# A change to a kernel

A Trainium2 kernel in raw Bass. Each change is traced through the code before it is run; then its result is given, and at the end why.

## The inputs

From the reference program:

~~~python
kernel_name = 'mk_seq_postln_d1_jaxref_r8_66d5f3'
~~~

The reference program's inputs, by name, type and shape:

~~~text
L0_attn_x: float32 [2, 2048, 128]
L0_attn_ln_gamma: float32 [128]
L0_attn_ln_beta: float32 [128]
L0_attn_in_proj_w: float32 [512, 128]
L0_attn_conv_w: float32 [256, 1, 4]
L0_attn_conv_b: float32 [256]
L0_attn_x_proj_w: float32 [96, 256]
L0_attn_dt_proj_w: float32 [256, 64]
L0_attn_dt_proj_b: float32 [256]
L0_attn_A_log: float32 [256, 16]
L0_attn_D: float32 [256]
L0_attn_out_proj_w: float32 [128, 256]
L0_ffn_Wg: float32 [128, 8]
L0_ffn_bg: float32 [8]
L0_ffn_W1: float32 [8, 128, 512]
L0_ffn_b1: float32 [8, 512]
L0_ffn_W2: float32 [8, 512, 128]
L0_ffn_b2: float32 [8, 128]
~~~

## The kernel

This version passes the check below. Parts that the changes do not touch are left out, as marked.

~~~python
from contextlib import ExitStack
import concourse.bass as bass
from concourse import mybir
ALU = mybir.AluOpType
ACT = mybir.ActivationFunctionType
BF16 = mybir.dt.bfloat16
F32 = mybir.dt.float32
U32 = mybir.dt.uint32
AX_X = mybir.AxisListType.X
P = 128
B, L, D = 2, 2048, 128
DI, N, RANK, TAPS = 256, 16, 64, 4
E, H = 8, 512
T = 512
UNITS = B * L // T
TT = T // P
HALVES = DI // P
# ... lines 18 to 20 left out
NTOK = B * L
MAXT = 2 * NTOK // P + E
# ... lines 23 to 25 left out
class Unit:
    def __init__(self, i, k):
        self.i, self.k, self.b = i, k, k % 2
    def value(self, per_unit, plus):
        fixed = per_unit * self.k + plus
        if self.i is None:
            return fixed
        assert fixed > 0
        return self.i * (2 * per_unit) + fixed
    def chunk(self, plus=0):
        c = self.k // 2 + plus
        return c if self.i is None else self.i + c
    def next(self):
        return Unit(self.i, self.k + 1)
    def prev(self):
        return Unit(self.i, self.k - 1)
class Tile:
    def __init__(self, i, k):
        self.i, self.k, self.ring = i, k, k % 4
    def value(self, plus, scale=1):
        fixed = scale * (self.k + plus)
        if self.i is None:
            return fixed
        assert fixed > 0
        return self.i * (4 * scale) + fixed
# ... lines 51 to 53 left out
    def at(self, size=1):
        fixed = self.k * size
        return bass.ds(fixed if self.i is None else self.i * (4 * size) + fixed, size)
    def back(self, lag):
        return Tile(self.i, self.k - lag)
def mamba_moe(nc, consts, spare_rows, spill, row_list, results, x, ln_gamma, ln_beta, in_proj_w, conv_w, conv_b, x_proj_w, dt_proj_w, dt_proj_b,
              A_log, Dskip, out_proj_w, Wg, bg, W1, b1, W2, b2, out):
    with ExitStack() as ctx:
        def sb(name, shape, dt=F32):
            return ctx.enter_context(nc.sbuf_tensor(name, shape, dt))
        def sem(name):
            return ctx.enter_context(nc.semaphore(name))
        def after(eng, semaphore, value):
            if isinstance(value, int) and value <= 0:
                return
            eng.wait_ge(semaphore, value)
        ident = sb("ident", [P, P])
        sel = sb("sel", [96, 4, P], BF16)
        fold = sb("fold", [P, 160])
        wtapT = sb("wtapT", [P, HALVES, TAPS, P])
        wzT = sb("wzT", [P, HALVES, P])
        woutT = sb("woutT", [P, HALVES, D])
        wxpT = sb("wxpT", [P, HALVES, RANK + 2 * N])
        wdtT = sb("wdtT", [RANK, HALVES, P])
        negA = sb("negA", [P, DI * N // P])
        aexp = sb("aexp", [P, DI * N // P])
        gam = sb("gam", [P, 1])
        bet = sb("bet", [P, 1])
        cw = sb("cw", [P, HALVES, TAPS])
        cb = sb("cb", [P, HALVES])
        dtb = sb("dtb", [P, HALVES])
        dsk = sb("dsk", [P, HALVES])
        wg_sb = sb("wg_sb", [P, E])
        bg_rep = sb("bg_rep", [P, E])
        before = sb("before", [P, P], BF16)
        ones = sb("ones", [P, P], BF16)
        w1_sb = sb("w1_sb", [P, E, H])
        w2_sb = sb("w2_sb", [P, E, HK, D])
# ... lines 92 to 97 left out
        xin = [sb(f"xin{b}", [P, TT, D]) for b in range(B)]
        hT = [sb(f"hT{b}", [P, T + TAPS - 1]) for b in range(B)]
        uc = [sb(f"uc{b}", [P, HALVES, T]) for b in range(B)]
        sz = [sb(f"sz{b}", [P, HALVES, T]) for b in range(B)]
        Brep = [sb(f"Brep{b}", [P, T]) for b in range(B)]
        Crep = [sb(f"Crep{b}", [P, T]) for b in range(B)]
        dparts = [sb(f"dparts{b}", [96, HALVES * 4, T], BF16) for b in range(B)]
        uparts = [sb(f"uparts{b}", [96, HALVES * 4, T], BF16) for b in range(B)]
        state = sb("state", [P, B, HALVES, 4, 4])
# ... lines 107 to 110 left out
        xdbl = sb("xdbl", [RANK + 2 * N, T])
        pre = sb("pre", [P, 4, T])
        t1, t2 = pre[:, 0:2, :], pre[:, 2:4, :]
        t3 = sb("t3", [P, HALVES, T])
# ... lines 115 to 129 left out
        yg = sb("yg", [P, HALVES, T])
# ... lines 131 to 162 left out
        region = sb("region", [P, MAXT])
        start = sb("start", [P, MAXT])
        expert = sb("expert", [P, MAXT])
        etab = sb("etab", [P, MAXT], U32)
        within = sb("within", [P, MAXT])
        lrow = sb("lrow", [P, MAXT])
        pick = sb("pick", [P, 3, MAXT])
        lists = sb("lists", [P, 3, P])
        dstf = sb("dstf", [P, MAXT])
        srcf = sb("srcf", [P, MAXT])
        fix1 = sb("fix1", [P, MAXT])
        fix2 = sb("fix2", [P, MAXT])
        dst_tab = sb("dst_tab", [P, MAXT], U32)
        src_tab = sb("src_tab", [P, MAXT], U32)
# ... lines 177 to 186 left out
        ycomb = decay[:].rearrange("p (b k) (t d) -> p b k t d", b=2, t=TT)
        xcomb = pre[:, 0:2, :].rearrange("p b (t d) -> p b t d", t=TT)
        total = t3[:].rearrange("p b (t d) -> p b t d", t=TT)
# ... lines 190 to 198 stand in the diff
        s_w = sem("weights_loaded")
        s_w2 = sem("gate_weights_and_constants_loaded")
        s_w3 = sem("expert_weights_loaded")
        s_k = sem("pool_constants")
# ... lines 203 to 205 left out
        s_negA = sem("negA_done")
        s_zero = sem("dve_constants")
        s_x = [sem(f"x_loaded{b}") for b in range(B)]
        s_parts = [sem(f"parts_loaded{b}") for b in range(B)]
        s_rep = [sem(f"bc_loaded{b}") for b in range(B)]
        s_xr = sem("xres_loaded")
        s_sp = sem("sync_steps")
        s_out = sem("out_stored")
        s_spill = sem("xn_spilled")
        s_list = sem("list_filled_with_spare_rows")
        s_zres = sem("results_zeroed")
        s_pos = sem("list_places")
        s_scat = [sem(f"rows_listed{b}") for b in range(B)]
        s_plan = sem("plan_steps")
# ... lines 220 to 246 left out
        s_fd = sem("front_bank_drained")
# ... lines 248 to 250 left out
        s_e = sem("e_done")
        s_1pe = sem("one_plus_e")
# ... lines 253 to 264 left out
        s_ex = sem("decay_done")
        s_bu = sem("inflow_done")
        s_sc = sem("scan_done")
        s_st = sem("state_kept")
        s_hc = sem("hc_done")
        s_y = sem("y_added")
        s_yd = sem("y_skip_added")
        s_yg = sem("y_gated")
        s_mf = sem("m_bank_filled")
        s_md = sem("m_bank_drained")
        s_res = sem("residual_done")
        s_cst = sem("ln1_stats")
        s_cag = sem("ln1_aggr")
        s_cve = sem("ln1_veps")
# ... lines 279 to 283 left out
        s_fs2 = sem("ln2_stats")
        s_fa2 = sem("ln2_aggr")
        s_fv2 = sem("ln2_veps")
        s_fr2 = sem("ln2_rstd")
        s_fin = sem("fin_done")
# ... lines 289 to 293 left out
        AHEAD = 12
        def tile_steps(eng, step):
            for n in range(AHEAD):
                step(Tile(None, n), lambda lag, n=n: n >= lag)
            with eng.Fori(0, (MAXT - AHEAD) // 4) as i:
                for k in range(4):
                    step(Tile(i, AHEAD + k), lambda lag: True)
            for n in range(MAXT, MAXT + 7):
# ... lines 302 to 304 left out
        def _(sp):
            def passed(semaphore, value):
                after(sp, semaphore, value)
                sp.sem_inc(s_sp, 1)
# ... lines 309 to 340 left out
            for b in range(B):
                sp.dma_start(xin[b][:], x[b, 0:T, :].rearrange("(t p) d -> p t d", p=P)).then_inc(s_x[b], 16)
# ... lines 343 to 359 left out
            sp.wait_ge(s_k, 1)
# ... lines 361 to 381 left out
            sp.wait_ge(s_hc, 8 * UNITS)
            sp.wait_ge(s_st, 8 * UNITS)
            sp.dma_start(b1_rep, b1.rearrange("e h -> (e h)").partition_broadcast(P)).then_inc(s_bias, 16)
            sp.wait_ge(s_y, 8 * UNITS)
            sp.dma_start(b2_rep, b2.rearrange("e d -> (e d)").partition_broadcast(P)).then_inc(s_bias, 16)
            spill_xn(last)
            for b in range(B):
                sp.wait_ge(s_scat[b], 64 * UNITS + 16)
# ... lines 390 to 393 left out
            sp.wait_ge(s_spill, 16 * UNITS + 16)
            sp.wait_ge(s_lod, 2 * UNITS)
            def rows(u, plus=0):
                return bass.ds(plus + (T * u.k if u.i is None else u.i * (2 * T) + T * u.k), T)
            def load_sum(u):
# ... lines 399 to 401 left out
                if u.i is None and u.k == 0:
                    for s_ring in e_sc:
                        sp.wait_ge(s_ring, 4 * MAXT)
                for k in range(2):
                    sp.dma_start(ycomb[:, u.b, k],
                                 results[rows(u, NTOK * k), :].rearrange("(t p) d -> p t d", p=P)).then_inc(s_in, 16)
            def store(u):
                passed(s_fin, u.value(1, 1))
                sp.dma_start(out[u.b, bass.ds(u.chunk() * T, T), :].rearrange("(t p) d -> p t d", p=P),
# ... lines 411 to 423 stand in the diff
            def link(ins):
                chain[0] += 1
                ins.then_inc(s_k, 1)
                pool.wait_ge(s_k, chain[0])
            link(nc.gpsimd.memset(hc[:], 0.0))
            link(nc.gpsimd.memset(ident[:], 0.0))
            link(nc.gpsimd.affine_select(out=ident[:], in_=ident[:], compare_op=ALU.not_equal, fill=1.0, base=0,
# ... lines 431 to 448 left out
            def power(out_, in_, ready, value, done):
                pool.wait_ge(ready, value)
                nc.gpsimd.tensor_tensor(out_, in_, minus_half[:], ALU.pow).then_inc(done, 1)
            def times_c(u, q):
                pool.wait_ge(s_sc, u.value(32, 4 * q + 4))
                after(pool, s_y, u.value(8, q - 1))
                if q == 0:
                    pool.wait_ge(s_rep[u.b], u.chunk(1) * 256)
                nc.gpsimd.tensor_tensor(hc[:, q % 2], hs[:, q % 2],
                                        Crep[u.b][:].unsqueeze(1).broadcast_to([P, 4, T]),
                                        ALU.mult).then_inc(s_hc, 1)
            def low_delta(u):
                pool.wait_ge(s_r1, u.value(2, 1))
                pool.wait_ge(s_mid, u.value(2, 1))
                nc.gpsimd.tensor_tensor(dpart[2][:], t1[:], dpart[1][:], ALU.subtract).then_inc(s_lod, 2)
            def carry(n):
                return nc.gpsimd.tensor_tensor(carrier[:, n:n + 1], minus_half[:, 0:1], minus_half[:, 0:1], ALU.mult)
            def list_rows(u, t):
                if t == 0:
                    pool.wait_ge(s_pos, u.value(1, 1))
                    carry(8 + u.b)
                for k in range(2):
                    n = 2 * t + k
                    nc.gpsimd.indirect_dma_start(
                        out=row_list, out_offset=bass.IndirectOffsetOnAxis(ap=pos[u.b][:, n:n + 1], axis=0),
                        in_=ids[u.b][:, t, k:k + 1], in_offset=None).then_inc(s_scat[u.b], 16)
            def unit(u, has_prev, has_next):
                if has_prev:
                    times_c(u.prev(), 7)
                for q in range(QUADS - 1):
# ... lines 479 to 490 stand in the diff
                        list_rows(u.prev(), t)
            first, last = Unit(None, 0), Unit(None, UNITS - 1)
            for b in range(B):
                nc.gpsimd.dma_start(ids[b][:].rearrange("p t k -> p (t k)"), consts[:, K_AT[b]:K_AT[b + 1]])                    .then_inc(s_scat[b], 16)
            for n in (1, 2):
                power(rstd[:], veps[:], s_fve, n, s_frs)
# ... lines 497 to 500 left out
            with pool.Fori(0, (UNITS - 2) // 2) as i:
                for k in (1, 2):
                    unit(Unit(i, k), True, True)
            unit(last, True, False)
            times_c(last, 7)
            power(crstd[:], cveps[:], s_cve, UNITS, s_crs)
            for t in range(TT):
                list_rows(last, t)
            def gather(t):
                pool.wait_ge(e_si, t.value(1))
                after(pool, e_xT, t.value(-3))
                after(pool, e_cg, t.value(-3))
# ... lines 513 to 516 left out
            def scatter(t):
                pool.wait_ge(e_ob, t.value(1))
                pool.wait_ge(e_di, t.value(1))
                after(pool, e_cs, t.value(-3))
# ... lines 521 to 524 left out
            def step(n, runs):
                if runs(0):
                    gather(n)
                if runs(7):
                    scatter(n.back(7))
# ... lines 530 to 540 stand in the diff
            pe.wait_ge(s_tap, 8)
            for h in range(HALVES):
                for k in range(TAPS):
                    nc.tensor.transpose(bank[h][:, P * k:P * k + P], wtap_raw[:, h, k, :], ident[:])
            for h in range(HALVES):
                nc.tensor.transpose(bank[2][:, P * h:P * h + P], win_raw[:, 2 + h, :], ident[:])
                nc.tensor.transpose(bank[2][:, P * (2 + h):P * (3 + h)], wout_raw[:, P * h:P * h + P], ident[:])
            for h in range(HALVES):
                nc.tensor.transpose(bank[3][:, 96 * h:96 * h + 96], wxp_raw[:, P * h:P * h + P], ident[0:96, 0:96])
                nc.tensor.transpose(bank[3][0:RANK, 256 + P * h:256 + P * h + P], wdt_raw[:, h, :], ident[:])
            nc.tensor.transpose(bank[4][:, 0:32], alog_raw, ident[0:32, 0:32]).then_inc(s_pT, 1)
            pe.wait_ge(s_pe, 7)
            pe.wait_ge(s_k, 14)
            def front_bank(u, use):
                after(pe, s_fd, u.value(8, use - 1))
                return fbanks[use % 2]
            def xhat_T(u):
                o = front_bank(u, 0)
                pe.wait_ge(s_xh, u.value(1, 1))
# ... lines 560 to 572 stand in the diff
                nc.tensor.matmul(o[:], wzT[:, h, :], hT[u.b][:, TAPS - 1:]).then_inc(s_ff, 1)
            def proj_x(u):
                o = front_bank(u, 5)
                pe.wait_ge(s_silu, u.value(2, 2))
                for h in range(HALVES):
                    ins = nc.tensor.matmul(o[0:96, :], wxpT[:, h, :], uc[u.b][:, h, :], start=(h == 0), stop=(h == 1))
                ins.then_inc(s_ff, 1)
            def proj_dt(u, h):
                o = front_bank(u, 6 + h)
                pe.wait_ge(s_fd, u.value(8, 6))
                nc.tensor.matmul(o[:], wdtT[:, h, :], xdbl[0:RANK, :]).then_inc(s_ff, 1)
            def replicate_delta(u, g):
                if g == 0:
                    pe.wait_ge(s_parts[u.b], u.chunk(1) * 384)
                after(pe, s_ex, u.value(32, g - 1))
                nc.tensor.matmul(drep[g % 2][:], sel[:, g // 4 % 4, :], dparts[u.b][:, 4 * (g // 16) + g % 4, :])\
                    .then_inc(s_dr, 1)
            def replicate_du(u, g):
                after(pe, s_bu, u.value(32, g - 1))
                nc.tensor.matmul(urep[g % 2][:], sel[:, g // 4 % 4, :], uparts[u.b][:, 4 * (g // 16) + g % 4, :])\
                    .then_inc(s_ur, 1)
            def add_states(u, q, tiles):
                m = q % 4
                if 0 in tiles:
                    pe.wait_ge(s_hc, u.value(8, q + 1))
                    if m == 0:
                        after(pe, s_yd, u.value(2, q // 4))
                for j in tiles:
                    ins = nc.tensor.matmul(ybank[32 * j:32 * j + 32, :], fold[:, 32 * m:32 * m + 32], hc[:, q % 2, j, :],
                                           start=(m == 0), stop=(m == 3))
                if 3 in tiles:
                    ins.then_inc(s_y, 1)
            def m_bank(u, use):
                pe.wait_ge(s_md, u.value(4, MUSES.index(use) + 1))
                return mbank
            def out_proj(u, ts):
                if 0 in ts:
                    m_bank(u, "oproj")
                    pe.wait_ge(s_yg, u.value(2, 2))
                for t in ts:
                    for h in range(HALVES):
                        ins = nc.tensor.matmul(mbank[:, P * t:P * t + P], yg[:, h, P * t:P * t + P], woutT[:, h, :],
                                               start=(h == 0), stop=(h == 1))
                if TT - 1 in ts:
                    ins.then_inc(s_mf, 1)
            def xn_T(u):
                o = m_bank(u, "xnT")
                pe.wait_ge(s_xn, u.value(1, 1))
                for t in range(TT):
                    ins = nc.tensor.transpose(o[:, P * t:P * t + P], xn[:, t, :], ident[:])
# ... lines 623 to 637 left out
                ins.then_inc(s_mf, 1)
            def states_at(g):
                q, n = (g - 9) // 4, (g - 9) % 4
# ... lines 641 to 648 stand in the diff
                    16: xn_T, 18: logits, 21: ranks}
            def unit(u, has_prev, has_next):
                replicate_delta(u, 0)
                replicate_delta(u, 1)
                for g in range(4 * QUADS):
# ... lines 654 to 658 left out
                    elif has_prev:
                        q, tiles = states_at(g + 32)
                        add_states(u.prev(), q, tiles)
                    if has_next and g in front:
                        front[g](u.next())
                    if has_next and g in ahead2:
                        ahead2[g](u.next().next())
                    if has_prev and g in back:
                        back[g](u.prev())
            first, last = Unit(None, 0), Unit(None, UNITS - 1)
            for u in (first, first.next()):
                for g in sorted(ahead2):
                    ahead2[g](u)
                if u is first:
                    for g in sorted(front):
                        front[g](u)
            pe.wait_ge(s_w2, 48)
            unit(first, False, True)
            with pe.Fori(0, (UNITS - 2) // 2) as i:
                for k in (1, 2):
                    unit(Unit(i, k), True, True)
            unit(last, True, False)
            for g in range(9):
                q, tiles = states_at(g + 32)
                add_states(last, q, tiles)
            for g in sorted(back):
                back[g](last)
            pe.wait_ge(s_lists, 48)
            pe.wait_ge(s_plan, 12)
            for n in range(3):
                c = min(P, LC - P * n)
                ins = nc.tensor.matmul(mbank[:, 0:MAXT], lists[0:c, n, :], pick[0:c, n, :], start=(n == 0), stop=(n == 2))
            ins.then_inc(s_pick, 1)
            def x_T(t):
# ... lines 693 to 700 stand in the diff
                                 w1_sb[:].rearrange("p e h -> p (e h)")[:, bass.ds(e * H, H)]).then_inc(e_h, 1)
            def hidden_T(t):
                pe.wait_ge(e_hb, t.value(1))
                after(pe, e_ge, t.value(-1))
                for k in range(HK):
# ... lines 706 to 713 stand in the diff
                    ins = nc.tensor.matmul(o_banks[t.ring % 2][:, 0:D], hTs[:, t.ring % 2, P * k:P * k + P],
# ... lines 715 to 729 stand in the diff
        def _(act):
            act.wait_ge(s_pT, 1)
            for h in range(HALVES):
                nc.scalar.copy(wtapT[:, h].rearrange("p k c -> p (k c)"), bank[h][:]).then_inc(s_pe, 1)
# ... lines 734 to 740 left out
            def h_evac(u):
                nc.scalar.copy(hT[u.b][:, 0:TAPS - 1], hT[u.b][:, T:]).then_inc(s_carry, 1)
                act.wait_ge(s_carry, u.value(1, 1))
                filled(u, 0)
                nc.scalar.activation(hT[u.b][:, TAPS - 1:], fbanks[0][:], ACT.Identity, bias=bet[:], scale=gam[:])\
                    .then_inc(s_fd, 1)
            def u_evac(u, h):
                filled(u, 1 + h)
                after(act, s_lod, u.value(2, 0))
                after(act, s_lo, u.value(2, 0))
                nc.scalar.activation(pre[:, 2 * h, :], fbanks[(1 + h) % 2][:], ACT.Identity, bias=cb[:, h:h + 1]).then_inc(s_fd, 1)
            def z_evac(u, h):
                filled(u, 3 + h)
                nc.scalar.activation(pre[:, 2 * h + 1, :], fbanks[(3 + h) % 2][:], ACT.Copy).then_inc(s_fd, 1)
            def silus(u):
                act.wait_ge(s_fd, u.value(8, 5))
                after(act, s_yd, u.value(2, -2))
                after(act, s_yg, u.value(2, -2))
                nc.scalar.activation(uc[u.b][:], pre[:, 0:4:2, :], ACT.Silu).then_inc(s_silu, 1)
                nc.scalar.activation(sz[u.b][:], pre[:, 1:4:2, :], ACT.Silu).then_inc(s_silu, 1)
            def xdbl_evac(u):
                filled(u, 5)
                after(act, s_rep[1 - u.b], u.prev().chunk(1) * 256 if (u.i is not None or u.k) else 0)
                nc.scalar.copy(xdbl[:], fbanks[1][0:96, :]).then_inc(s_fd, 1)
            def dt_evac(u, h):
                filled(u, 6 + h)
                o = fbanks[h]
                nc.scalar.activation(t1[:, h, :], o[:], ACT.Abs, bias=dtb[:, h:h + 1]).then_inc(s_abs, 1)
                nc.scalar.activation(t4[:, h, :], o[:], ACT.Relu, bias=dtb[:, h:h + 1]).then_inc(s_fd, 1)
            def exponential(u):
                act.wait_ge(s_abs, u.value(2, 2))
                nc.scalar.activation(t1[:], t1[:], ACT.Exp, scale=-1.0).then_inc(s_e, 1)
            def logarithm(u):
                act.wait_ge(s_1pe, u.value(1, 1))
                nc.scalar.activation(t3[:], t2[:], ACT.Ln).then_inc(s_ln, 1)
            def hi_part(u, n):
                if n == 0:
                    after(act, s_parts[1 - u.b], u.prev().chunk(1) * 384 if (u.i is not None or u.k) else 0)
                act.wait_ge((s_delta, s_du)[n], u.value(1, 1))
                nc.scalar.copy((dpart, upart)[n][0][:], (t3, t4)[n][:]).then_inc(s_hi, 1)
            def mid_part(u, n):
                act.wait_ge(s_r1, u.value(2, n + 1))
                nc.scalar.copy((dpart, upart)[n][1][:], (t1, t2)[n][:]).then_inc(s_mid, 1)
            def decays(u, g):
                act.wait_ge(s_dr, u.value(32, g + 1))
                after(act, s_sc, u.value(32, g - 3))
# ... lines 787 to 794 left out
            front = {1: lambda u: u_evac(u, 0), 2: lambda u: u_evac(u, 1), 5: lambda u: z_evac(u, 0),
# ... lines 796 to 798 left out
            ahead2 = {20: h_evac}
            back = {18: xnT_evac, 22: gate_exp}
            def unit(u, has_prev, has_next):
# ... lines 802 to 815 left out
            act.wait_ge(s_negA, 1)
# ... lines 817 to 821 left out
            for g in sorted(back):
                back[g](last)
            def x_evac(t):
                act.wait_ge(e_xT, t.value(1))
                after(act, e_h, t.value(-1))
                nc.scalar.copy(xTs[:, t.ring % 2, :], xT_banks[t.ring % 2][:, 0:P]).then_inc(e_xe, 1)
            def gelu(t):
                act.wait_ge(e_hT, t.value(1))
                after(act, e_o, t.value(-1))
                nc.scalar.activation(hTs[:, t.ring % 2, :], hT_banks[t.ring % 2][:], ACT.Gelu).then_inc(e_ge, 1)
            def step(n, runs):
                if runs(3):
                    x_evac(n.back(3))
                if runs(5):
                    gelu(n.back(5))
            act.wait_ge(s_y, 8 * UNITS)
            tile_steps(act, step)
        @block.vector
        def _(dve):
            nc.vector.memset(state[:], 0.0).then_inc(s_zero, 1)
            for b in range(B):
                nc.vector.memset(hT[b][:, T:], 0.0).then_inc(s_zero, 1)
            dve.wait_ge(s_w, 16 * 11)
            for h in range(HALVES):
                for k in range(TAPS):
                    nc.vector.tensor_scalar(wtap_raw[:, h, k, :], win_raw[:, h, :], cw[:, h, k:k + 1], None,
                                            ALU.mult).then_inc(s_tap, 1)
            dve.wait_ge(s_pe, 7)
            nc.vector.tensor_scalar(negA[:], aexp[:], -1.0, None, ALU.mult).then_inc(s_negA, 1)
            def moments(u, src, st, mvar, ve, eps, s1, s2, s3):
                for t in range(TT):
                    ins = nc.vector.bn_stats(st[:, t, :], src[:, t, :])
                ins.then_inc(s1, 1)
                dve.wait_ge(s1, u.value(1, 1))
                nc.vector.tensor_copy(zero2[:], zero2[:])
                for t in range(TT):
                    ins = nc.vector.bn_aggr(mvar[:, t, :], st[:, t, :])
                ins.then_inc(s2, 1)
                dve.wait_ge(s2, u.value(1, 1))
                nc.vector.tensor_scalar(ve[:], mvar[:, :, 1], eps, None, ALU.add).then_inc(s3, 1)
            def normalise(u, dst, src, mvar, rs, ready, done):
                dve.wait_ge(ready, u.value(1, 1))
                for t in range(TT):
                    ins = nc.vector.tensor_scalar(dst[:, t, :], src[:, t, :], mvar[:, t, 0:1], rs[:, t:t + 1],
                                                  ALU.subtract, ALU.mult)
                ins.then_inc(done, 1)
            def front_stats(u):
                dve.wait_ge(s_x[u.b], u.chunk(1) * 16)
                moments(u, xin[u.b], bst, mv, veps, 1e-6, s_fst, s_fag, s_fve)
            def front_norm(u):
                after(dve, s_ff, u.value(8, -7))
                normalise(u, xhat, xin[u.b], mv, rstd, s_frs, s_xh)
            def one_plus_e(u):
                dve.wait_ge(s_e, u.value(1, 1))
                nc.vector.tensor_scalar(t2[:], t1[:], 1.0, None, ALU.add).then_inc(s_1pe, 1)
            def softplus(u):
                dve.wait_ge(s_ln, u.value(1, 1))
                nc.vector.scalar_tensor_tensor(t2[:], t2[:], 1.0, t1[:], ALU.subtract, ALU.subtract).then_inc(s_nc, 1)
                dve.wait_ge(s_nc, u.value(1, 1))
                nc.vector.tensor_tensor(t3[:], t3[:], t2[:], ALU.subtract).then_inc(s_l1p, 1)
                dve.wait_ge(s_l1p, u.value(2, 1))
                nc.vector.tensor_tensor(t3[:], t3[:], t1[:], ALU.min).then_inc(s_l1p, 1)
                dve.wait_ge(s_l1p, u.value(2, 2))
                nc.vector.tensor_tensor(t3[:], t3[:], t4[:], ALU.add).then_inc(s_delta, 1)
            def delta_u(u):
                dve.wait_ge(s_delta, u.value(1, 1))
                nc.vector.tensor_tensor(t4[:], t3[:], uc[u.b][:], ALU.mult).then_inc(s_du, 1)
            def rest(u, n):
                dve.wait_ge(s_hi, u.value(2, n + 1))
                dst, src, part = ((t1, t3, dpart), (t2, t4, upart))[n]
                nc.vector.tensor_tensor(dst[:], src[:], part[0][:], ALU.subtract).then_inc(s_r1, 1)
            def low_du(u):
                dve.wait_ge(s_r1, u.value(2, 2))
                dve.wait_ge(s_mid, u.value(2, 2))
                nc.vector.tensor_tensor(upart[2][:], t2[:], upart[1][:], ALU.subtract).then_inc(s_lo, 2)
            def inflows(u, g):
                dve.wait_ge(s_ur, u.value(32, g + 1))
                if g == 0:
                    dve.wait_ge(s_rep[u.b], u.chunk(1) * 256)
                after(dve, s_sc, u.value(32, g - 1))
                nc.vector.tensor_tensor(inflow[:, g % 2, :], urep[g % 2][:], Brep[u.b][:], ALU.mult).then_inc(s_bu, 1)
            def keep(u, q):
                dve.wait_ge(s_sc, u.value(32, 4 * q + 4))
                nc.vector.tensor_copy(state[:, u.b, q // 4, q % 4, :], hs[:, q % 2, :, T - 1]).then_inc(s_st, 1)
            def scan(u, g):
# ... lines 907 to 909 left out
                if j == 0:
                    after(dve, s_hc, u.value(8, q - 1))
                    after(dve, s_st, u.value(8, q - 1))
                nc.vector.tensor_tensor_scan(hs[:, q % 2, j, :], decay[:, j, :], inflow[:, g % 2, :],
                                             state[:, u.b, q // 4, q % 4, j:j + 1], ALU.mult, ALU.add).then_inc(s_sc, 1)
            def post(u, h):
                dve.wait_ge(s_y, u.value(8, 4 * h + 4))
                nc.vector.scalar_tensor_tensor(yg[:, h, :], uc[u.b][:, h, :], dsk[:, h:h + 1], ybank[:],
                                               ALU.mult, ALU.add).then_inc(s_yd, 1)
                dve.wait_ge(s_yd, u.value(2, h + 1))
                nc.vector.tensor_tensor(yg[:, h, :], yg[:, h, :], sz[u.b][:, h, :], ALU.mult).then_inc(s_yg, 1)
            def residual(u):
                dve.wait_ge(s_mf, u.value(4, 1))
                dve.wait_ge(s_xr, u.value(16, 16))
                nc.vector.scalar_tensor_tensor(res[:].rearrange("p t d -> p (t d)"),
                                               xres[:].rearrange("p t d -> p (t d)"), 2.0, mbank[:],
                                               ALU.mult, ALU.add).then_inc(s_md, 1)
                dve.wait_ge(s_md, u.value(4, 2))
                nc.vector.tensor_copy(zero2[:], res[:, 0, 0:1]).then_inc(s_res, 1)
                moments(u, res, cst, cmv, cveps, 1e-5, s_cst, s_cag, s_cve)
            def norm1(u):
                dve.wait_ge(s_spill, u.value(16, 16))
                normalise(u, xn, res, cmv, crstd, s_crs, s_xn)
            def at(u, n):
                return u.value(GATE, n)
            def gate(u):
                dve.wait_ge(s_mf, u.value(4, 3))
                nc.vector.tensor_tensor(lg[:], mbank[:, 0:TT * E].rearrange("p (t e) -> p t e", e=E),
                                        bg_rep[:].unsqueeze(1).broadcast_to([P, TT, E]), ALU.add).then_inc(s_md, 1)
# ... lines 939 to 943 left out
                dve.wait_ge(s_gate, at(u, 1))
# ... lines 945 to 949 left out
                dve.wait_ge(s_gate, at(u, 3))
                nc.vector.tensor_copy(topf[:], topi[:, :, 0:2]).then_inc(s_gate, 1)
                dve.wait_ge(s_gate, at(u, 4))
# ... lines 953 to 957 left out
                nc.vector.tensor_tensor(taken[:], oh[:, :, 0, :], oh[:, :, 1, :], ALU.add).then_inc(s_gate, 1)
            def place(u):
                dve.wait_ge(s_gex, u.value(1, 1))
                nc.vector.reduce_sum(esum[:], ex[:], AX_X).then_inc(s_gate, 1)
                dve.wait_ge(s_gate, at(u, 6))
                nc.vector.reciprocal(erec[:], esum[:]).then_inc(s_gate, 1)
                dve.wait_ge(s_gate, at(u, 7))
                w = 2 * TT
                here = bass.ds(w * u.k if u.i is None else u.i * (2 * w) + w * u.k, w)
                nc.vector.tensor_tensor(probs[:, here].rearrange("p (t k) -> p t k", k=2), ex[:, :, 0:2],
                                        erec[:].unsqueeze(2).broadcast_to([P, TT, 2]), ALU.mult).then_inc(s_gate, 1)
                dve.wait_ge(s_mf, u.value(4, 4))
                counts = mbank[:, 0:(TT + 1) * E].rearrange("p (t e) -> p t e", e=E)
                nc.vector.tensor_tensor(rank[:], counts[:, 0:TT, :], run[:].unsqueeze(1).broadcast_to([P, TT, E]),
                                        ALU.add).then_inc(s_gate, 1)
                dve.wait_ge(s_gate, at(u, 9))
                nc.vector.tensor_tensor(run[:], run[:], counts[:, TT, :], ALU.add).then_inc(s_md, 1)
                for k in range(2):
                    ins = nc.vector.tensor_tensor(masked[:, :, k, :], oh[:, :, k, :], rank[:], ALU.mult)
                ins.then_inc(s_gate, 1)
                dve.wait_ge(s_gate, at(u, 10))
                nc.vector.reduce_sum(posf[:].rearrange("p t k -> p (t k)"), masked[:].rearrange("p t k e -> p (t k) e"),
                                     AX_X).then_inc(s_gate, 1)
                dve.wait_ge(s_scat[u.b], u.chunk() * 128 + 16)
                nc.vector.tensor_scalar(ids[u.b][:], ids[u.b][:], 2.0 * T, None, ALU.add).then_inc(s_gate, 1)
                dve.wait_ge(s_gate, at(u, 11))
                nc.vector.tensor_copy(pos[u.b][:], posf[:].rearrange("p t k -> p (t k)")).then_inc(s_gate, 1)
                dve.wait_ge(s_gate, at(u, 13))
                dve.sem_inc(s_pos, 1)
            front = {17: one_plus_e, 19: softplus, 20: delta_u,
                     22: lambda u: rest(u, 0), 23: lambda u: rest(u, 1), 26: low_du}
            ahead2 = {7: front_stats, 14: front_norm}
            back = {6: lambda u: post(u, 1), 9: residual, 13: norm1, 17: gate, 21: place}
            def unit(u, has_prev, has_next):
                for g in range(4 * QUADS):
# ... lines 993 to 999 left out
                    if has_next and g in front:
                        front[g](u.next())
                    if has_next and g in ahead2:
                        ahead2[g](u.next().next())
                    if has_prev and g in back:
                        back[g](u.prev())
# ... lines 1006 to 1008 left out
            first, last = Unit(None, 0), Unit(None, UNITS - 1)
            nc.vector.memset(zero2[:], 0.0).then_inc(s_zero, 1)
# ... lines 1011 to 1017 stand in the diff
            front_norm(first.next())
            for g in sorted(front):
                front[g](first)
# ... lines 1021 to 1024 left out
            with dve.Fori(0, (UNITS - 2) // 2) as i:
                for k in (1, 2):
                    unit(Unit(i, k), True, True)
            unit(last, True, False)
            for g in sorted(back):
                back[g](last)
# ... lines 1031 to 1035 left out
            dve.wait_ge(s_md, 4 * UNITS + 1)
# ... lines 1037 to 1040 left out
            plan(nc.vector.tensor_tensor_scan(cum[:], one8, tiles[:],
                                              0.0, ALU.mult, ALU.add))
            cums = cum[:].unsqueeze(1).broadcast_to([P, MAXT, E])
# ... lines 1044 to 1062 left out
            def source(t):
                after(dve, e_g[t.ring], t.dmas(0))
                nc.vector.tensor_copy(src_now[:, t.ring:t.ring + 1], src_tab[:, t.at()]).then_inc(e_si, 1)
            def hidden_bias(t):
# ... lines 1067 to 1069 left out
                nc.vector.tensor_tensor(hbuf[:, t.ring % 2, :], h_banks[t.ring % 2][:], b1_rep[:, bass.ds(e * H, H)],
                                        ALU.add).then_inc(e_hb, 1)
            def output_bias(t):
                e = dve.value_load(etab[0:1, t.at()], min_val=0, max_val=E - 1)
                dve.wait_ge(e_o, t.value(1))
                after(dve, e_sc[t.ring], t.dmas(0))
                nc.vector.tensor_tensor(ybuf[:, t.ring, :], o_banks[t.ring % 2][:, 0:D], b2_rep[:, bass.ds(e * D, D)],
                                        ALU.add).then_inc(e_ob, 1)
                nc.vector.tensor_copy(dst_now[:, t.ring:t.ring + 1], dst_tab[:, t.at()]).then_inc(e_di, 1)
            def step(n, runs):
                if runs(0):
                    source(n)
                if runs(4):
                    hidden_bias(n.back(4))
                if runs(6):
                    output_bias(n.back(6))
            dve.wait_ge(s_bias, 32)
            tile_steps(dve, step)
            def add_experts(u):
                w = 2 * TT
                here = bass.ds(w * u.k if u.i is None else u.i * (2 * w) + w * u.k, w)
                nc.vector.tensor_copy(pcur[:, u.b].rearrange("p t k -> p (t k)"), probs[:, here]).then_inc(c_p, 1)
                dve.wait_ge(c_p, u.value(1, 1))
                dve.wait_ge(c_in[u.b], u.chunk(1) * 48)
                for k in range(2):
                    for t in range(TT):
                        ins = nc.vector.scalar_tensor_tensor(
                            total[:, u.b, t, :], ycomb[:, u.b, k, t, :], pcur[:, u.b, t, k:k + 1],
# ... lines 1098 to 1115 stand in the diff
        "L0_attn_out_proj_w", "L0_ffn_Wg", "L0_ffn_bg", "L0_ffn_W1", "L0_ffn_b1", "L0_ffn_W2", "L0_ffn_b2"]
K_PARTS = [2 * TT, 2 * TT, E, NTOK // P, MAXT, 3, E, E]
K_AT = [sum(K_PARTS[:n]) for n in range(len(K_PARTS) + 1)]
CONSTS = K_AT[-1]
def kernel(**inputs):
# ... lines 1121 to 1131 left out
    wide = [first_rows - 2 * T, first_rows - T, np.arange(E)[None] * NTOK + 0 * p, np.arange(NTOK // P)[None] * P + 0 * p,
            np.arange(MAXT)[None] + 0 * p, p + P * np.arange(3)[None], np.arange(E)[None] + 0 * p, 1 + 0 * p + np.zeros((1, E))]
# ... lines 1134 to 1145 left out
~~~

## The check

Each version is built for the chip and then run in the instruction-level simulator with its race detector on. The run must end, and the outputs must be finite and agree with the reference within bounds. A version can fail by a data race, a semaphore race, a deadlock, NaN or inf, wrong values, a read of memory that it has not written, or a refusal by the build. The simulator fills memory that was never written with NaN and refuses most reads of bytes that still belong to an earlier tile.

## Change 1, to the kernel above

~~~diff
--- before.py
+++ after.py
@@ -190,9 +190,9 @@
         final = t4[:].rearrange("p b (t d) -> p b t d", t=TT)
         pcur = sb("pcur", [P, 2, TT, 2])
         fst = sb("fst", [P, TT, 6])
-        fmv = sb("fmv", [P, TT, 2])
-        fveps = sb("fveps", [P, TT])
-        frstd = sb("frstd", [P, TT])
+        fmv = [sb(f"fmv{b}", [P, TT, 2]) for b in range(2)]
+        fveps = [sb(f"fveps{b}", [P, TT]) for b in range(2)]
+        frstd = [sb(f"frstd{b}", [P, TT]) for b in range(2)]
         bank = [ctx.enter_context(nc.psum_tensor(f"bank{i}", [P, 512], F32)) for i in range(8)]
         drep, urep, ybank, fbanks, mbank = bank[0:2], bank[2:4], bank[4], bank[5:7], bank[7]
         xT_banks, h_banks, hT_banks, o_banks = (bank[0], bank[7]), bank[1:3], bank[3:5], bank[5:7]
@@ -411,13 +411,13 @@
                              final[:, u.b]).then_inc(s_out, 16)
             load_sum(Unit(None, 0))
             load_sum(Unit(None, 1))
-            store(Unit(None, 0))
             with sp.Fori(0, (UNITS - 2) // 2) as i:
                 for k in (1, 2):
                     load_sum(Unit(i, k + 1))
-                    store(Unit(i, k))
+                    store(Unit(i, k - 1))
+            store(Unit(None, UNITS - 2))
             store(Unit(None, UNITS - 1))
-            sp.wait_ge(s_out, 16 * UNITS + 16)
+            sp.wait_ge(s_out, 16 * UNITS + 32)
         @block.gpsimd
         def _(pool):
             chain = [0]
@@ -479,12 +479,12 @@
                     if has_prev:
                         if q == 2:
                             power(crstd[:], cveps[:], s_cve, u.value(1, 0), s_crs)
-                        if q == 6:
-                            list_rows(u.prev(), 0)
                     if q == 2 and has_next:
                         power(rstd[:], veps[:], s_fve, u.value(1, 3), s_frs)
                     if q == 6 and has_next:
                         low_delta(u.next())
+                    if q == 6 and has_prev:
+                        list_rows(u.prev(), 0)
                     times_c(u, q)
                 if has_prev:
                     for t in range(1, TT):
@@ -530,11 +530,11 @@
             pool.wait_ge(s_spill, 16 * UNITS + 16)
             pool.wait_ge(s_y, 8 * UNITS)
             tile_steps(pool, step)
-            power(frstd[:], fveps[:], s_fv2, 1, s_fr2)
+            power(frstd[0][:], fveps[0][:], s_fv2, 1, s_fr2)
             with pool.Fori(0, (UNITS - 2) // 2) as i:
                 for k in (1, 2):
-                    power(frstd[:], fveps[:], s_fv2, Unit(i, k).value(1, 1), s_fr2)
-            power(frstd[:], fveps[:], s_fv2, UNITS, s_fr2)
+                    power(frstd[k % 2][:], fveps[k % 2][:], s_fv2, Unit(i, k).value(1, 1), s_fr2)
+            power(frstd[1][:], fveps[1][:], s_fv2, UNITS, s_fr2)
         @block.tensor
         def _(pe):
             pe.wait_ge(s_k, 3)
@@ -560,13 +560,15 @@
                 for t in range(TT):
                     ins = nc.tensor.transpose(o[:, P * t:P * t + P], xhat[:, t, :], ident[:])
                 ins.then_inc(s_ff, 1)
-            def conv_first(u):
-                pe.wait_ge(s_fd, u.value(8, 1))
-                conv_u(u, 0, 0)
-            def conv_u(u, h, k):
-                o = front_bank(u, 1 + h) if k == 0 else fbanks[(1 + h) % 2]
-                ins = nc.tensor.matmul(o[:], wtapT[:, h, k, :], hT[u.b][:, k:k + T], start=(k == 0), stop=(k == TAPS - 1))
-                if k == TAPS - 1:
+            def conv_u(u, h, taps):
+                o = fbanks[(1 + h) % 2]
+                if 0 in taps:
+                    front_bank(u, 1 + h)
+                    pe.wait_ge(s_fd, u.value(8, 1))
+                for k in taps:
+                    ins = nc.tensor.matmul(o[:], wtapT[:, h, k, :], hT[u.b][:, k:k + T],
+                                           start=(k == 0), stop=(k == TAPS - 1))
+                if TAPS - 1 in taps:
                     ins.then_inc(s_ff, 1)
             def proj_z(u, h):
                 o = front_bank(u, 3 + h)
@@ -641,8 +643,8 @@
                 if q % 4 == 3:
                     return q, ((0, 1), (2, 3), (), ())[n]
                 return q, (n,)
-            ahead2 = {21 + 4 * h + k: (lambda u, h=h, k=k: conv_u(u, h, k)) for h in range(HALVES) for k in range(TAPS)}
-            ahead2.update({17: xhat_T, 21: conv_first})
+            ahead2 = {17: xhat_T, 21: lambda u: conv_u(u, 0, (0, 1)), 22: lambda u: conv_u(u, 0, (2, 3)),
+                      23: lambda u: conv_u(u, 1, (0, 1)), 24: lambda u: conv_u(u, 1, (2, 3))}
             front = {2: lambda u: proj_z(u, 0), 3: lambda u: proj_z(u, 1), 13: proj_x,
                      15: lambda u: proj_dt(u, 0), 16: lambda u: proj_dt(u, 1)}
             back = {9: lambda u: out_proj(u, (0, 1)), 10: lambda u: out_proj(u, (2, 3)),
@@ -693,8 +695,7 @@
                 pe.wait_ge(e_g[t.ring], t.dmas(1))
                 after(pe, e_xe, t.value(-1))
                 nc.tensor.transpose(xT_banks[t.ring % 2][:, 0:P], xg[:, t.ring, :], ident[:]).then_inc(e_xT, 1)
-            def hidden(t):
-                e = pe.value_load(etab[0:1, t.at()], min_val=0, max_val=E - 1)
+            def hidden(t, e):
                 pe.wait_ge(e_xe, t.value(1))
                 after(pe, e_hb, t.value(-1))
                 nc.tensor.matmul(h_banks[t.ring % 2][:], xTs[:, t.ring % 2, :],
@@ -706,8 +707,7 @@
                     ins = nc.tensor.transpose(hT_banks[t.ring % 2][:, P * k:P * k + P],
                                               hbuf[:, t.ring % 2, P * k:P * k + P], ident[:])
                 ins.then_inc(e_hT, 1)
-            def output(t):
-                e = pe.value_load(etab[0:1, t.at()], min_val=0, max_val=E - 1)
+            def output(t, e):
                 pe.wait_ge(e_ge, t.value(1))
                 after(pe, e_ob, t.value(-1))
                 for k in range(HK):
@@ -715,15 +715,28 @@
                                            w2_sb[:].rearrange("p e k d -> p (e k d)")[:, bass.ds(e * (HK * D) + k * D, D)],
                                            start=(k == 0), stop=(k == HK - 1))
                 ins.then_inc(e_o, 1)
+            def expert_of(t):
+                return pe.value_load(etab[0:1, t.at()], min_val=0, max_val=E - 1)
+            known = {}
             def step(n, runs):
+                if n.i is not None and n.k == AHEAD:
+                    known.clear()
+                if n.i is None and n.k >= MAXT:
+                    known.clear()
+                if runs(4):
+                    known[n.k - 4] = expert_of(n.back(4))
+                e_h_now = known.get(n.k - 4)
+                if runs(6) and n.k - 6 not in known:
+                    known[n.k - 6] = expert_of(n.back(6))
+                e_o_now = known.get(n.k - 6)
                 if runs(3):
                     x_T(n.back(3))
                 if runs(4):
-                    hidden(n.back(4))
+                    hidden(n.back(4), e_h_now)
                 if runs(5):
                     hidden_T(n.back(5))
                 if runs(6):
-                    output(n.back(6))
+                    output(n.back(6), e_o_now)
             pe.wait_ge(s_w3, 32)
             tile_steps(pe, step)
         @block.scalar
@@ -1011,7 +1024,7 @@
             dve.wait_ge(s_zero, 4)
             dve.sem_inc(s_md, 1)
             dve.sem_inc(s_spill, 16)
-            dve.sem_inc(s_out, 16)
+            dve.sem_inc(s_out, 32)
             front_stats(first)
             front_norm(first)
             front_stats(first.next())
@@ -1098,18 +1111,17 @@
                             xcomb[:, u.b, t, :] if k == 0 else total[:, u.b, t, :], ALU.mult, ALU.add)
                     ins.then_inc((c_1, c_2)[k], 1)
                     dve.wait_ge((c_1, c_2)[k], u.value(1, 1))
-                moments(u, total[:, u.b], fst, fmv, fveps, 1e-5, s_fs2, s_fa2, s_fv2)
+                moments(u, total[:, u.b], fst, fmv[u.b], fveps[u.b], 1e-5, s_fs2, s_fa2, s_fv2)
             def norm2(u):
-                after(dve, s_out, u.value(16, 0))
-                normalise(u, final[:, u.b], total[:, u.b], fmv, frstd, s_fr2, s_fin)
-            for u in (Unit(None, 0), ):
-                add_experts(u)
-                norm2(u)
+                dve.wait_ge(s_out, u.value(16, 16))
+                normalise(u, final[:, u.b], total[:, u.b], fmv[u.b], frstd[u.b], s_fr2, s_fin)
+            add_experts(Unit(None, 0))
             with dve.Fori(0, (UNITS - 2) // 2) as i:
                 for k in (1, 2):
                     add_experts(Unit(i, k))
-                    norm2(Unit(i, k))
+                    norm2(Unit(i, k - 1))
             add_experts(Unit(None, UNITS - 1))
+            norm2(Unit(None, UNITS - 2))
             norm2(Unit(None, UNITS - 1))
 _INS = ["L0_attn_x", "L0_attn_ln_gamma", "L0_attn_ln_beta", "L0_attn_in_proj_w", "L0_attn_conv_w", "L0_attn_conv_b",
         "L0_attn_x_proj_w", "L0_attn_dt_proj_w", "L0_attn_dt_proj_b", "L0_attn_A_log", "L0_attn_D",
~~~

### Trace

1. The diff, in its order.
- `fmv`, `fveps` and `frstd` become lists of two.
- SP: `store` trails by one more unit, and the final `s_out` wait becomes `16 * UNITS + 32`.
- Pool: `list_rows(u.prev(), 0)` moves behind `low_delta(u.next())` at q 6.
- Pool: final `power` calls pick a buffer by parity.
- PE: `conv_first` is dropped, and `conv_u` takes tap pairs at g 21 to 24 in `fbanks`.
- PE: the expert index is loaded at the start of `step` and kept in `known`.
- DVE: the initial `s_out` increment becomes 32.
- DVE: `norm2` lags `add_experts` by one unit.

2. Sizes: UNITS = 8, MAXT = 72. The statistics lists add 8*4 + 4*4 + 4*4 = 64 bytes per partition, so a space sum is skipped. Buffers are only renamed; no plain `fmv`, `fveps` or `frstd` remains in the printed lines.

3. DVE tail order. Before the loop comes `add_experts(0)`. The loop runs i = 0..2, k = 1, 2: add 1, norm 0; add 2, norm 1; up to add 6, norm 5. Then add 7, norm 6, norm 7. Does add 1 spoil what norm 0 still needs? It writes `total[:, 1]`, `fmv[1]`, `fveps[1]`; norm 0 reads the index 0 copies. `fst` is shared, but `bn_aggr` of unit 0 was waited through `s2` before add 1 begins. Add 2 rewrites `total[:, 0]` and `fmv[0]` after norm 0 on DVE, a write behind an earlier read: its own wait on `c_p`, for a copy issued after norm 0, stands between. The doubled statistics and that wait close this.

4. Pool `power`. Unit 0 uses index 0, loop k = 1 index 1, k = 2 index 0, unit 7 index 1: these equal `u.b`. Can power 2 overwrite `frstd[0]` while norm 0 reads it? It waits `s_fv2` >= 3, which comes from add 2, behind norm 0 on DVE and behind waits on later DVE results. Can add 2 overwrite `fveps[0]` while power 0 reads it? Norm 0 waited `s_fr2` >= 1, so power 0 had finished. Norm u waits `s_fr2` u + 1, written in order by Pool. Closed.

5. `s_out`. DVE adds 32 at the start. Norm u waits 16u + 16: 16 and 32 are met by the start value, unit 2 needs 48 (store 0), unit 7 needs 128 (stores 0 to 5). Each protects `final[:, u.b]`, whose last reader is store u - 2. The old wait 16u with 16 at the start named the same store. The fixed part for `Unit(i, 0)` is 16, so the assertion `fixed > 0` holds. End: 32 + 8*16 = 160, the value in SP's last wait.
Does the lag add a mix of increments? Store 1 may be in flight when norm 2 waits for store 0. The Trainium skill's DMA page warns that two DMAs sharing one semaphore can fill each other's count. Store 1 is triggered by norm 1 and the wait sits in norm 2, with the same target store, in both versions; so the pairs in flight are unchanged and the checker has already met this wait. On silicon that page's hazard remains, but the diff adds no new one.

6. SP order: load 0, load 1, then load 2, store 0, load 3, store 1, to load 7, store 5, store 6, store 7. Is there a cycle? Add 2 needs load 2, and store 0 needs norm 0, which needs add 1 and load 1, already issued. Load 2's own wait stands in lines 399 to 401, left out. Reuse of `xcomb` and `ycomb` index 0 requires add 0 finished; even a wait on norm 0 (`s_fin` >= 1) needs only load 1. Load 3 with a wait on norm 1 needs add 2 and load 2, issued earlier. No cycle for a wait on unit u - 2; the unseen line decides the rest.

7. Pool q 6. `low_delta(u.next())` waits `s_r1` from DVE g 22 and `s_mid` from ACT. `list_rows(u.prev(), 0)` waits `s_pos` from DVE g 21. Could DVE or ACT need the delayed listing before g 22 or 23? `place` waits `s_scat[u.b] >= chunk*128 + 16`, the listing of the unit two earlier with the same parity, already issued in an earlier Pool unit. Nothing printed at g 22 or 23 uses `s_scat`. `times_c(u, 6)` follows both, as before. No cycle.

8. PE convolution. Uses 1 and 2 go to `fbanks[1]` and `fbanks[0]`, as use % 2 does. At g 21 `front_bank(u, 1)` waits `s_fd` 8u (all of the previous unit drained), then 8u + 1 (the `h_evac`, which filled `hT`). At g 23 use 2 waits 8u + 1, so bank use 0 is drained. The taps run 0,1 then 2,3, with start at 0 and stop at 3, and `s_ff` rises once per half. Between the pairs only other banks are written: mbank is bank 7, ybank bank 4, drep and urep banks 0 to 3. `front` uses 3 to 7 of the earlier unit end at g 16. `u_evac` runs in the following unit at g 1 and 2, and proj_z use 3 waits 8u + 2. The prologue's `sorted(ahead2)` visits 17, 21, 22, 23, 24 with the right lambdas. Finishing earlier removes no wait.

9. `known`. Prologue: n = 4 loads key 0, n = 6 finds it, n = 11 loads key 7. Loop: k = 12 clears, loads 8 and 6; 13 loads 9 and 7; 14 loads 10 and reuses 8; 15 loads 11 and reuses 9. Key 8 means tile 4i + 8 within one body pass, so no value crosses the back edge. Epilogue: n = 72 clears, loads 68 and 66, and every later step clears again. Each index matches its tile.

10. Is `etab` ready at the earlier load? At n = 3 PE has already run `x_T(0)`, whose `e_g` wait follows the gather, `e_si`, and DVE's `source(0)` behind the plan. So the first load at n = 4 still stands after it. Are two values held at once safe? `e_h_now` and `e_o_now` come from separate `value_load` calls and live for at most two steps where used. Whether the builder gives each its own register is not settled by the printed lines. The load count falls (24 from 32 or so).

11. Weighing. No certain fault was found. The riskiest new access is norm u reading `total`, `fmv[u.b]` and `frstd[u.b]` after add u + 1; parity indexing and the `s_fr2` wait close it. Remaining doubt lies in register lifetime of the held indices and in the hidden wait of `load_sum`. The forecast is a pass.

Verdict before the run: it passes the check (chance of passing: 82 in 100).

### Result

The version failed with a semaphore race.

~~~text
SemaphoreRace: SP (I-471) increments semaphore 117:out_stored from 128 to 144 and is not ordered after DVE (I-6866)'s wait for it >= 128, which can be met by SP (I-466) (incremented it to 128) and also by this update: on hardware the wait may pass after either.
~~~

## Trying a fix

The DVE wait I-6866 for `s_out` >= 128 is `norm2` of unit 7: 16*7 + 16. Its count is the start value 32 plus stores 0 to 5, so I-466 is store 5 and I-471, 128 to 144, is store 6. Store 6 follows `s_fin` from norm 6, which precedes norm 7's wait on DVE. SP now issues `store(Unit(None, UNITS - 2))` directly behind the loop's store 5, with no wait for store 5 and no `load_sum` between them. Earlier, load 7 stood there; its left-out lines likely supplied the order. Step 5's claim of unchanged pairs misses this. Store 6 can be ordered behind store 5's completion. One SP wait supplies that and keeps the lag; the loop's stores still have loads between them.

~~~diff
--- before.py
+++ after.py
@@ -416,4 +416,5 @@
                     load_sum(Unit(i, k + 1))
                     store(Unit(i, k - 1))
+            sp.wait_ge(s_out, 16 * UNITS)
             store(Unit(None, UNITS - 2))
             store(Unit(None, UNITS - 1))
~~~

The new wait reaches 128 with store 5, already issued, so it cannot form a cycle. Stores 6 and 7 follow it in SP order: its own count is safe, and store 6 rises after the increments that norm 7 counts. Store 7 follows norm 7 through `s_fin`, and the total stays 160. No space changes. The remaining risk is a later fault near the end, or wrong values, that the race hid; earlier units had already run, so a pass is likely. Chance of passing: 89 in 100.

The patched version passed the check.

The run confirms that the `s_out` race is gone; the patched version was not run on a chip. `sp.wait_ge(s_out, 16 * UNITS)` cures the fault at its source and gives up only the overlap of stores 5 and 6. The loop's stores have no such printed wait between them. That `load_sum` orders them is the try's guess at left-out lines, and no run tested it alone.

## Why change 1 failed

An increment that a wait does not count is safe when it is ordered after the wait, or after the increments that the wait counted. Store 6 had neither order. Before the change the start value was 16 and the wait 112, again for store 5, and `load_sum` and `add_experts` of unit 7 stood in between. Together they protected the pair: load 7 is issued behind store 5 on SP's queue, and `add_experts` of unit 7 waits on `c_in` before norm 7's wait.

A chip can be harmed (not run): the Trainium skill's DMA page says that two DMAs in flight on one semaphore can fill each other's count, so `final[:, 1]` could be rewritten while store 5 still reads it.

The trace in hindsight. Step 5 went wrong. It raised the exact hazard and closed it with "the pairs in flight are unchanged and the checker has already met this wait". That took the earlier pass as proof of order. No line was named that holds store 6 back until unit 7's wait has passed or store 5 has landed.

Step 3 had already written "then add 7, norm 6, norm 7", the one place where two norms run with no `add_experts` between them. Step 6 had "store 5, store 6, store 7", the matching place with no load between stores. Side by side they ask for the missing order: the patched version supplies it with one wait on SP.

"On silicon that page's hazard remains" named the hazard, yet step 11 dropped it from the remaining doubts. The end of that sentence, "but the diff adds no new one", was false: in the new tail nothing holds store 6 behind store 5 or behind norm 7's wait. The registers of `known` were not what failed. The hidden wait of `load_sum` was doubted only as a possible cycle, not as a possible source of order that the tail lacks. The other counts checked, 24 loads against 32 and the final 160, hold.

To carry over. When a change moves the waits on a semaphore shared by successive DMAs, find for each wait the next increment after its target. Name the line that orders it after the wait or after the increments that the wait counts, or that shows those increments landed before the wait is reached, especially in the drained tail of a pipelined loop. That the earlier version passed with the same pair is not such a line.
